# A change to a kernel

A Trainium2 kernel in raw Bass. Each change is traced through the code before it is run; then its result is given, and at the end why.

## The inputs

From the reference program:

~~~python
kernel_name = 'mk_gnn_preln_d4_gnn_r64_4281f3'
~~~

The reference program's inputs, by name, type and shape:

~~~text
x: float32 [100000, 64]
src: int32 [50000]
dst: int32 [50000]
edge_attr_16: float32 [50000, 16]
edge_type_4: int32 [50000]
edge_weight1: float32 [50000, 1]
node_type_2: int32 [100000]
L0_gnn_w1_l: float32 [64, 128]
L0_gnn_w1_r: float32 [64, 128]
L0_gnn_w1_e: float32 [1, 128]
L0_gnn_att1: float32 [8, 16]
L0_gnn_b1: float32 [128]
L0_gnn_w2_l: float32 [128, 128]
L0_gnn_w2_r: float32 [128, 128]
L0_gnn_w2_e: float32 [1, 128]
L0_gnn_att2: float32 [2, 64]
L0_gnn_b2: float32 [64]
L0_gnn_wc: float32 [64, 64]
L0_gnn_bc: float32 [64]
L0_gnn_ln_g: float32 [64]
L0_gnn_ln_b: float32 [64]
L0_gnn_wr: float32 [64, 64]
L0_gnn_br: float32 [64]
L0_gnn_lnr_g: float32 [64]
L0_gnn_lnr_b: float32 [64]
L1_gnn_W: float32 [64, 64]
L1_gnn_a: float32 [1, 128]
L2_gnn_weight: float32 [8, 64, 64]
L2_gnn_w_comp: float32 [16, 8]
L2_gnn_bias: float32 [1, 64]
L3_gnn_W_l: float32 [64, 64]
L3_gnn_b_l: float32 [64]
L3_gnn_W_r: float32 [64, 64]
L3_gnn_b_r: float32 [64]
L3_gnn_W_e: float32 [16, 64]
L3_gnn_att: float32 [4, 16]
L3_gnn_bias: float32 [64]
L3_gnn_gamma: float32 [64]
L3_gnn_beta: float32 [64]
~~~

## The kernel

This version passes the check below. Parts that the changes do not touch are left out, as marked.

~~~python
from contextlib import ExitStack
import concourse.bass as bass
from concourse import mybir
ALU = mybir.AluOpType
ACT = mybir.ActivationFunctionType
F32 = mybir.dt.float32
I32 = mybir.dt.int32
BF16 = mybir.dt.bfloat16
X = mybir.AxisListType.X
P = 128
N, D = 100000, 64
E = 50000
CH = 512
J = CH // P
NCH = -(-E // CH)
EP = NCH * CH
EF = EP // P
U = 2
NIT = NCH // U
SENT = EP - 1
BIG = 1.0e30
SKIP = 1 << 20
NTAB = -(-N // P)
EPS = 1e-5
SLOPE = 0.2
SORTED = 1 << (E - 1).bit_length()
SF = SORTED // P
SLAST = E - (P - 1) * EF
HALF = N // 2
# ... lines 30 to 36 stand in the diff
        self.eng, self.sem, self.per = eng, sem, per_step
    def at(self, it):
        self.base, self.n = it * self.per, 0
    def __call__(self, ins):
        self.n += 1
        ins.then_inc(self.sem, 1)
        self.eng.wait_ge(self.sem, self.base + self.n)
    def done(self):
        assert self.n == self.per, (self.n, self.per)
def steps(eng, body, last=NIT):
# ... lines 47 to 49 left out
def hold(eng, turn, *waits):
    for sem, value in waits:
        eng.wait_ge(sem, value)
        eng.sem_inc(turn, 1)
# ... lines 54 to 73 left out
def flow(eng, stages, total=NCH, slots=2, looped=True, alike=None):
    stages = [(s[0], s[1], total if len(s) < 3 else s[2]) for s in stages]
    lag = max(s for s, _, _ in stages)
    first = -(-(lag + slots) // slots) * slots
    last = (alike or total) // slots * slots
# ... lines 79 to 97 left out
def chunks_of(k, slots, total=NCH):
# ... lines 99 to 101 left out
class Mem:
# ... lines 103 to 110 left out
    def sb(self, name, shape, dt=F32):
        return self.ctx.enter_context(self.nc.sbuf_tensor(f"{self.tag}_{name}", shape, dt))
    def ps(self, name, shape, dt=F32):
        return self.ctx.enter_context(self.nc.psum_tensor(f"{self.tag}_{name}", shape, dt))
    def sem(self, name):
        self.semaphores.append(self.nc.alloc_semaphore(f"{self.tag}_{name}"))
        return self.semaphores[-1]
    def sems(self, name, n=U):
        return [self.sem(f"{name}{i}") for i in range(n)]
def prologue_block(nc, a, T, C):
    with ExitStack() as ctx:
        m = Mem(nc, ctx, "su")
        dstp = m.sb("dstp", [P, EF], I32)
        dstc = m.sb("dstc", [P, EF], I32)
        dstn = m.sb("dstn", [P, EF], I32)
        ewp = m.sb("ewp", [P, EF])
        etp = m.sb("etp", [P, EF], I32)
        fp = m.sb("fp", [P, EF])
        fc = m.sb("fc", [P, EF])
        fn = m.sb("fn", [P, EF])
        st = m.sb("st", [P, EF])
        keep = m.sb("keep", [P, EF])
        en = m.sb("en", [P, EF])
# ... lines 134 to 140 stand in the diff
        ones = m.sb("ones", [2, CH * 7])
        minus = m.sb("minus", [1, 1])
        beyond = m.sb("beyond", [1, EP - E], I32)
        ewb = [m.sb(f"ewb{i}", [P, EF], BF16) for i in range(3)]
# ... lines 145 to 151 stand in the diff
        counted = m.sb("counted", [P, EF], I32)
        s_ab, s_iota, s_p5, s_pe, s_end = (m.sem(x) for x in "ab iota p5 pe end".split())
        pw = m.ps("pw", [P, P])
# ... lines 155 to 159 left out
        s_ch, s_parts, s_wr = m.sem("ch"), m.sem("parts"), m.sem("wr")
        s_sc = m.sems("sc", 4)
        s_id = m.sem("id")
# ... lines 163 to 166 left out
        bits = m.sb("bits", [P, SF], I32)
# ... lines 168 to 173 left out
        s_sort, s_seed, s_cl, s_ld, s_tq, s_tp, s_tr, sorted_, s_so, s_ids = (
            m.sem(x) for x in "sort seed cl ld tq tp tr sorted so ids".split())
        lp = T["XL"].rearrange("n w -> (n w)").unsqueeze(1)
# ... lines 177 to 188 left out
            return out
        @block.vector
        def _(dve):
# ... lines 192 to 197 stand in the diff
            nc.vector.memset(beyond[:, :], SKIP)
            nc.vector.memset(ewp[:, :], 0.0)
            nc.vector.memset(etp[:, :], 0)
            nc.vector.memset(eap[:, :], 0.0)
            nc.vector.memset(ones[:, :], 1.0)
            for t, v in ((C["ident"], 0.0), (C["att1b"], 0.0),
# ... lines 204 to 209 stand in the diff
            nc.vector.tensor_copy(fp[:, :], dstp[:, :])
            nc.vector.tensor_copy(fc[:, :], dstc[:, :])
            nc.vector.tensor_copy(etf[:, :], etp[:, :])
            ch(nc.vector.tensor_copy(fn[:, :], dstn[:, :]))
            nc.vector.tensor_tensor(keep[:, :], fp[:, :], fc[:, :], ALU.is_equal)
# ... lines 215 to 230 stand in the diff
            ch(v.tensor_scalar(gray[:, :], place[:, :], 1, None, ALU.logical_shift_right))
            ch(v.tensor_tensor(gray[:, :], gray[:, :], place[:, :], ALU.bitwise_xor))
            dve.wait_ge(s_ld, 16 * 2)
            dve.wait_ge(pads, 1)
            ch(v.tensor_scalar(pay[0][:, :], srcs[:, :], -float(HALF), None, ALU.add))
            v.tensor_scalar(sign[:, :], pay[0][:, :], 0.0, None, ALU.is_lt)
            ch(v.tensor_scalar(pay[1][:, :], pay[0][:, :], -1.0, float(LEAST - 1), ALU.mult, ALU.add))
            ch(v.scalar_tensor_tensor(bits[:, :], pay[0][:, :], float(LEAST), pay[1][:, :], ALU.add, ALU.max))
# ... lines 239 to 244 left out
            def halves(t, d):
                by = t[:, :].rearrange("p (g two d) -> p g two d", two=2, d=d)
# ... lines 247 to 252 left out
            def exchange(cur, d):
                h_ = lambda t: t[:, :].rearrange("p (g d) -> p g d", d=d)
                (ka, kb), (pa, pb) = halves(key[cur], d), halves(pay[cur], d)
                nk, np_ = halves(key[1 - cur], d), halves(pay[1 - cur], d)
# ... lines 257 to 316 left out
            for q in range(2):
                v.tensor_scalar(C["relp"][:, q:q + 1], p5[:, :], float(4 * q), None, ALU.add)
# ... lines 319 to 323 left out
        def _(pool):
            nc.gpsimd.iota(pos[:, :], [[1, EF]], base=0, channel_multiplier=EF).then_inc(pl, 1)
            pool.wait_ge(pads, 1)
            nc.gpsimd.affine_select(out=C["ident"][:, :], in_=C["ident"][:, :], compare_op=ALU.not_equal, fill=1.0,
                                    base=0, pattern=[[-1, P]], channel_multiplier=1).then_inc(s_id, 1)
# ... lines 329 to 350 stand in the diff
                    sp.dma_start(dst[0:1, 1:EF], src[0:lo].unsqueeze(0)).then_inc(loads, 16)
                    sp.dma_start(dst[1:P - 1, :], src[lo:lo + (P - 2) * EF].rearrange("(p f) -> p f", f=EF)).then_inc(loads, 16)
                    left = E - lo - (P - 2) * EF
                    sp.dma_start(dst[P - 1:P, 0:left], src[E - left:E].unsqueeze(0)).then_inc(loads, 16)
                else:
                    full = (P - 1) * EF
                    s0 = -before
                    sp.dma_start(dst[0:P - 1, :], src[s0:s0 + full].rearrange("(p f) -> p f", f=EF)).then_inc(loads, 16)
                    left = E - s0 - full
                    sp.dma_start(dst[P - 1:P, 0:left], src[s0 + full:E].unsqueeze(0)).then_inc(loads, 16)
            padded(dstp, a["dst"], 1)
            padded(dstc, a["dst"])
# ... lines 363 to 377 stand in the diff
            for dram, sbt in ((T["SCAT"], scat), (T["POS"], pos), (T["LAST"], st),
                              (T["KEEP"], keep), (T["ENDM"], en), (T["ET"], etf)):
                sp.dma_start(full(dram), sbt[:, :]).then_inc(stores, 16)
                n += 16
            for row in range(9):
                sp.dma_start(full(T["EWP"][row]), ewb[row % 3][:, :]).then_inc(stores, 16)
                n += 16
            sp.dma_start(T["EA"][0:16, 0:E], a["edge_attr_t"]).then_inc(stores, 16)
            sp.dma_start(T["EA"][0:16, E:EP], eap[0:16, :]).then_inc(stores, 16)
            n += 32
            sp.dma_start(T["EA"][16:18, :].rearrange("a (b c) -> a b c", c=CH * 7),
                         ones[:, :].unsqueeze(1).to_broadcast([2, NCH // 7, CH * 7])).then_inc(stores, 16)
            n += 16
            sp.dma_start(T["RANK"][E:EP].unsqueeze(0), beyond[:, :]).then_inc(stores, 16)
            sp.dma_start(T["SSRC"][0:1].unsqueeze(0), minus[:, :]).then_inc(stores, 16)
# ... lines 393 to 397 left out
            sp.wait_ge(s_ch, 1 + PART_OPS)
            for l, name in enumerate(("we1p", "we2p")):
                for row in range(9):
                    sp.dma_start(C[name][row:row + 1, :], wparts[row // 3][0:1, l * P:(l + 1) * P]).then_inc(s_parts, 16)
            sp.wait_ge(s_parts, 16 * 18)
            sp.wait_ge(s_ids, 64)
            sp.wait_ge(stores, n)
        @block.scalar
        def _(act):
# ... lines 407 to 414 stand in the diff
                return 1
            loads_ += load(C["wz1"][0:64, :], a["L0_gnn_w1_l"])
            loads_ += load(C["wz1"][64:128, :], a["L0_gnn_w1_r"])
# ... lines 418 to 425 left out
            loads_ += load(C["we3"][16:17, 0:D], a["L3_gnn_b_l"].unsqueeze(0))
            loads_ += load(C["we3"][17:18, 0:D], a["L3_gnn_b_r"].unsqueeze(0))
            loads_ += load(C["b1"][:, :], a["L0_gnn_b1"].unsqueeze(1))
            loads_ += load(C["b2"][:, :], a["L0_gnn_b2"].unsqueeze(1))
# ... lines 430 to 448 left out
            for name, of, H, W in (("att1b", "L0_gnn_att1", 8, 16), ("att2b", "L0_gnn_att2", 2, 64), ("att3b", "L3_gnn_att", 4, 16)):
                for h in range(H):
                    loads_ += load(C[name][h * W:(h + 1) * W, h:h + 1], a[of][h].unsqueeze(1))
            for n, cur in enumerate(current_at_turns()):
                act.wait_ge(s_tp, n + 1)
                last = nc.scalar.activation(key[cur][:, :], bk[:, :], ACT.Copy)
                if n // 2 + 1 == len(turns):
                    last = nc.scalar.activation(pay[cur][:, :], bp[:, :], ACT.Copy)
                last.then_inc(s_tr, 1)
            act.wait_ge(wl, 16 * loads_)
# ... lines 459 to 464 stand in the diff
                for tile_, bank in ((key[cur], bk), (pay[cur], bp))[:2 if n // 2 + 1 == len(turns) else 1]:
                    for b in range(SF // P):
                        last = nc.tensor.transpose(bank[:, b * P:(b + 1) * P], tile_[:, b * P:(b + 1) * P], C["ident"][:, :])
                last.then_inc(s_tp, 1)
            pe.wait_ge(s_ab, 1)
            for q in range(2):
                nc.tensor.matmul(pw[:, q * D:(q + 1) * D], ab[:, q, :], C["w1"][:, :], start=True, stop=True)
            nc.tensor.transpose(pt[:, :], C["w1"][:, :], C["ident"][0:D, 0:D])
# ... lines 473 to 481 stand in the diff
    ch(v.tensor_copy(parts[0][:, :], x[:, :]))
    ch(v.tensor_tensor(rest[0][:, :], x[:, :], parts[0][:, :], ALU.subtract))
    ch(v.tensor_copy(parts[1][:, :], rest[0][:, :]))
    ch(v.tensor_tensor(rest[1][:, :], rest[0][:, :], parts[1][:, :], ALU.subtract))
    ch(v.tensor_copy(parts[2][:, :], rest[1][:, :]))
def positions_block(nc, T):
    with ExitStack() as ctx:
        m = Mem(nc, ctx, "po")
        full = lambda t: t.rearrange("(p f) -> p f", f=EF)
        kind = [m.sb(f"kind{i}", [P, EF], I32) for i in range(2)]
        et, ks, rel = (m.sb(x, [P, EF]) for x in ("et", "ks", "rel"))
        s_ld, s_done, s_st = (m.sem(x) for x in "ld done st".split())
# ... lines 494 to 503 left out
        def _(dve):
            v = nc.vector
            dve.wait_ge(s_ld, 48)
            v.tensor_copy(ks[:, :], kind[0][:, :])
            v.scalar_tensor_tensor(rel[:, :], kind[1][:, :], 4.0, et[:, :], ALU.mult, ALU.add).then_inc(s_done, 1)
LN_OPS = 9
ROOT_SEED = float(0x5F300000 + (1 << 23))
ROOT_SCALE = 1.10606751939365 / 4.0
ROOT_A, ROOT_B = (-0.9322618031379118, 1.8184306153336605), (-4.37773760592639, 5.608073367639728)
def row_moments(nc, x, bn):
# ... lines 514 to 523 stand in the diff
    ch(v.tensor_tensor(b3, b1, b1, ALU.mult))
    ch(v.scalar_tensor_tensor(b1, b3, 16.0, b2, ALU.mult, ALU.add))
    ch(v.tensor_scalar(b3.bitcast(I32), b1.bitcast(I32), -0.5, ROOT_SEED, ALU.mult, ALU.add))
    ch(v.tensor_tensor(b2, b3, b3, ALU.mult))
    ch(v.scalar_tensor_tensor(b1, b2, ROOT_SCALE, b1, ALU.mult, ALU.mult))
    v.scalar_tensor_tensor(b2, b1, ROOT_A[0], b1, ALU.add, ALU.mult)
    ch(v.scalar_tensor_tensor(y, b1, ROOT_B[0], b1, ALU.add, ALU.mult))
    ch(v.scalar_tensor_tensor(b3, b2, ROOT_A[1], b3, ALU.add, ALU.mult))
    ch(v.scalar_tensor_tensor(y, y, ROOT_B[1], b3, ALU.add, ALU.mult))
    v.scalar_tensor_tensor(bias, mean2, -0.5, y, ALU.mult, ALU.mult).then_inc(ready, 1)
def gat_block(nc, a, T, C, tag, H, R, wide):
    with ExitStack() as ctx:
        m = Mem(nc, ctx, tag)
        W = P if wide else D
        SL = 4
        L = 2 if wide else 3
        slots = range(SL)
        NE = 18 if tag == "g" else 9
        padded = tag == "g"
        xg = [m.sb(f"xg{k}", [P, J, 2, XW if tag == "a" else W]) for k in slots]
        ends = [m.sb(f"ends{k}", [P, CH]) for k in slots]
# ... lines 545 to 553 left out
        both = R < P
        if not both:
            den = [m.sb(f"den{k}", [P, CH]) for k in slots]
        recT = [m.sb(f"recT{k}", [P, J, H]) for k in slots]
        msg = m.sb("msg", [R, CH])
        num = [m.sb(f"num{k}", [P, CH]) for k in slots]
        if wide:
# ... lines 561 to 569 stand in the diff
        if tag == "g":
            em = [m.sb(f"em{k}", [P, J]) for k in slots]
            s_em = m.sems("em", SL)
# ... lines 573 to 575 left out
        s_g, s_xb, s_ext, s_ends, s_st, s_xst = (m.sems(x, SL) for x in "g xb ext ends st xst".split())
        s_ps = m.sem("ps")
        names = "gap sq bs bc ln hn hT h z zs zt xl s ed ex den rec sum o div oE turn pturn spturn clear chz ch1 ch3 ch4 tail at"
        S = {n: m.sem(n) for n in names.split()}
        block = ctx.enter_context(nc.Block())
        split = lambda t: t.rearrange("r (p j) -> r p j", j=J)
        table = T[{"a": "XL", "b": "H1", "g": "D3"}[tag]]
        NG = 16 * J * 2
# ... lines 584 to 586 left out
        def _(sp):
            def stored(n, k, q, old):
# ... lines 589 to 599 left out
            def segment_ends(n, k, q, old):
                if old:
                    hold(sp, S["spturn"], (S["ed"], n - SL + 1))
                sp.dma_start(ends[k][:, :], line(T["LAST"], n, P)).then_inc(s_ends[k], 16)
# ... lines 604 to 611 left out
            def keep_kinds(n, k, q, old):
                hold(sp, S["spturn"], (S["at"], n + 1))
                for i, name in enumerate(("KSRC", "KDST")):
                    sp.dma_start(words(T[name], n), kind[k][:, i, :]).then_inc(s_gst[k], 16)
# ... lines 616 to 626 left out
        def _(pool):
            def gather(n, k, q, old):
# ... lines 629 to 634 left out
                for i in range(2):
                    for j in range(J):
                        nc.gpsimd.indirect_dma_start(
                            xg[k][:, j, i, :], None, table,
                            bass.IndirectOffsetOnAxis(ap=C["at"][:, i, n * J + j:n * J + j + 1], axis=0)
                            ).then_inc(s_g[k], 16)
            flow(pool, [(0, gather)], slots=SL, looped=False)
        @block.vector
        def _(dve):
# ... lines 644 to 657 left out
            def norm(n, k, q, old):
                ch1.at(n)
                dve.wait_ge(s_g[k], NG * (q + 1))
# ... lines 661 to 664 left out
                if later(n):
                    dve.wait_ge(S["hn"], n)
# ... lines 667 to 681 left out
            def maximum(n, k, q, old):
                ch3.at(n)
                dve.wait_ge(S["s"], n + 1)
                dve.wait_ge(s_ends[k], 16 * (q + 1))
# ... lines 686 to 712 left out
            def quotients(n, k, q, old):
# ... lines 714 to 728 left out
                if tag == "a":
                    to, of = by_head(oE[k][:, :, :].rearrange("p j r -> p (j r)")), by_head(bO[:, :])
                    v.scalar_tensor_tensor(to, of, 0.0, bcast(rec, R // H), ALU.max, ALU.mult
                                           ).then_inc(S["oE"], 1)
                else:
# ... lines 734 to 737 left out
                    v.tensor_tensor(heads_of(oE[k][:, :, 0, :]), heads_of(of),
                                    recT[k][:, :, :].unsqueeze(3).to_broadcast([P, J, H, R // H]), ALU.mult
                                    ).then_inc(S["oE"], 1)
            if wide:
                stages = [(L, leaky), (L + 2, quotients), (L + 1, denominator), (L + 1, sums), (L, maximum)]
            else:
# ... lines 744 to 749 stand in the diff
                v.tensor_copy(C["bsum"][:, :], bB[:, 0:1].to_broadcast([P, P])).then_inc(S["bc"], 1)
                dve.wait_ge(S["bc"], 1)
        @block.scalar
# ... lines 753 to 773 stand in the diff
                    act.dma_start(rows(T["HN3"], n), hn[k][:, :, 1, :]).then_inc(s_xst[k], 16)
            def turned(n, k, q, old):
                act.wait_ge(S["hT"], n + 1)
                if old:
                    act.wait_ge(S["z"], n - SL + 1)
                if wide:
                    f(hT2[k][:, :], bT2[:, :], ACT.Copy)
                f(hT[k][:, :], bT[:, :], ACT.Copy).then_inc(S["h"], 1)
            def features(n, k, q, old):
# ... lines 783 to 785 left out
                if wide:
                    f(xl[k][:, :], bX[0:R, :], ACT.Copy).then_inc(S["xl"], 1)
                else:
                    f(xl[k][:, :], bZ[D:P, :] if tag == "g" else bX[:, :], ACT.Identity,
                      bias=C["bl3" if tag == "g" else "b1"][:, 0:1]).then_inc(S["xl"], 1)
            def values(n, k, q, old):
# ... lines 792 to 794 left out
                f(zt[k][0:R, :], bZ[0:R, :], ACT.Copy, scale=SLOPE).then_inc(S["zs"], 1)
            def exponents(n, k, q, old):
# ... lines 797 to 802 left out
                f(gap[:, 1, :], ed[k][:, :], ACT.Relu, scale=-1.0).then_inc(S["gap"], 1)
                act.wait_ge(S["gap"], n + 1)
                f(ex[k][:, :, :], gap[:, :, :], ACT.Exp, scale=-1.0).then_inc(S["ex"], 1)
# ... lines 806 to 812 left out
            if wide:
                stages = [(L - 1, features), (L - 2, turned), (L, exponents), (L + 2, results)]
            else:
                stages = [(L, values), (L, features), (L - 1, normed), (L - 1, turned), (L, exponents), (L + 2, results)]
# ... lines 817 to 821 left out
            if tag == "a":
                f(C["brow"][:, :], C["b1row"][:, :], ACT.Relu).then_inc(S["tail"], 1)
# ... lines 824 to 826 left out
            if tag == "b":
                f(C["brow"][:, 0:D], C["b1row"][:, 0:D], ACT.Copy, scale=0.0).then_inc(S["tail"], 1)
# ... lines 829 to 832 left out
        def _(pe):
# ... lines 834 to 837 left out
            def turn(n, k, q, old):
                if wide:
                    pe.wait_ge(s_g[k], NG * (q + 1))
                else:
                    pe.wait_ge(S["hn"], n + 1)
# ... lines 843 to 888 left out
            if wide:
                stages = [(L, scores), (L - 1, project), (L - 2, turn), (L + 1, results)]
            else:
                stages = [(L, project), (L, scores), (L - 1, turn), (L + 1, results)]
# ... lines 893 to 895 left out
def mlp_block(nc, T, C):
    with ExitStack() as ctx:
        m = Mem(nc, ctx, "m")
        SL = 4
        four, two = range(SL), range(2)
# ... lines 901 to 903 left out
        bn = m.sb("bn", [P, 2 * J, 6])
        sm = m.sb("sm", [P, 6, 2 * J])
# ... lines 906 to 912 left out
        s_hr, s_st = m.sems("hr", SL), m.sems("st", SL)
        s_th, s_h = m.sem("th"), m.sem("h")
        s_mm, s_xn, s_sc, s_g, s_bn = ([m.sem(f"{x}{l}") for l in two] for x in "mm xn sc g bn".split())
        s_t, s_gT, s_d1, s_one, s_pturn, s_f, s_chn = (m.sem(x) for x in "t gT d1 one pturn f chn".split())
        s_chs = [m.sem(f"chs{l}") for l in two]
        block = ctx.enter_context(nc.Block())
        gain = (("lng", "lnb"), ("lrg", "lrb"))
        at = [m.sb(f"at{k}", [P, J], I32) for k in four]
        place = [m.sb(f"place{k}", [P, J], I32) for k in four]
        s_at, s_rank, s_rturn, s_spturn = m.sems("at", SL), m.sems("rank", SL), m.sem("rturn"), m.sem("spturn")
# ... lines 923 to 945 left out
        def _(pe):
# ... lines 947 to 962 left out
            def turn(n, k, q, old):
# ... lines 964 to 979 left out
        def _(dve):
# ... lines 981 to 987 left out
            chn = Chain(dve, s_chn, LN_OPS)
            gains = [Chain(dve, s_chs[l], 1) for l in two]
            def moments(l):
                def fn(n, k, q, old):
                    dve.wait_ge(s_mm[l], n + 1)
                    row_moments(nc, pa[l][k % 2], bn[:, l * J:(l + 1) * J, :]).then_inc(s_bn[l], 1)
                    dve.wait_ge(s_bn[l], n + 1)
                return fn
            def factors(n, k, q, old):
                chn.at(n)
                whole = not isinstance(n, int)
                if later(n):
                    dve.wait_ge(s_xn[0], n if whole else min(n, NCH))
# ... lines 1001 to 1004 left out
            def scale(l):
                gb, bb = (C[x][:, :].unsqueeze(1).to_broadcast([P, J, D]) for x in gain[l])
                def fn(n, k, q, old):
                    gains[l].at(n)
                    dve.wait_ge(s_xn[l], n + 1)
                    if old:
                        dve.wait_ge(s_g[l], n - SL + 1)
# ... lines 1012 to 1015 left out
            def add(n, k, q, old):
                dve.wait_ge(s_g[1], n + 1)
# ... lines 1018 to 1023 left out
        def _(act):
            f = nc.scalar.activation
            def inputs(n, k, q, old):
# ... lines 1027 to 1030 left out
            def normed(l):
                def fn(n, k, q, old):
# ... lines 1033 to 1035 left out
                    for j in range(J):
                        last = f(xn[l][k][:, j, :], pa[l][k % 2][:, j, :], ACT.Identity,
                                 bias=sm[:, 5, l * J + j:l * J + j + 1], scale=sm[:, 4, l * J + j:l * J + j + 1])
# ... lines 1039 to 1059 left out
def logit_block(nc, T, C):
    with ExitStack() as ctx:
        m = Mem(nc, ctx, "l")
        SL = 4
        K = 8
        NB = EP // (P * K)
        slots = range(SL)
# ... lines 1067 to 1070 left out
        hn = [m.sb(f"hn{k}", [P, 2, K, D]) for k in slots]
        pr = m.sb("pr", [P, 2, K, D])
        st = [m.sb(f"st{k}", [P, 2, K]) for k in slots]
        bn = m.sb("bn", [P, 2 * K, 6])
        sm = m.sb("sm", [P, 6, 2 * K])
        s_ix, s_g, s_ld, s_hs, s_es = (m.sems(x, SL) for x in "ix g ld hs es".split())
        s_xs, s_f, s_hn, s_e, s_ch, s_che, s_turn = (m.sem(x) for x in "xs f hn e ch che turn".split())
        block = ctx.enter_context(nc.Block())
        NG = 16 * K
# ... lines 1080 to 1103 left out
        def _(dve):
            v = nc.vector
            ch, che = Chain(dve, s_ch, 1 + LN_OPS), Chain(dve, s_che, 1)
# ... lines 1107 to 1156 left out
def pairs_block(nc, T, C, e):
    with ExitStack() as ctx:
        m = Mem(nc, ctx, "pr")
        full = lambda t: t.rearrange("(p f) -> p f", f=EF)
        s, t, own, to, raw = (m.sb(x, [P, EF]) for x in "s t own to raw".split())
        col = m.sb("col", [P, 2])
        row = m.sb("row", [1, 2, P])
# ... lines 1164 to 1167 left out
        s_ld, s_st, s_ch, s_col, s_row, s_carry, s_cin = (m.sem(x) for x in "ld st ch col row carry cin".split())
# ... lines 1169 to 1205 left out
def permute_block(nc, T, C, tag, index, value, out):
    with ExitStack() as ctx:
        m = Mem(nc, ctx, tag)
        SL = 4
        at = m.sb("at", [P, EF], I32)
        atf, near, part, col = (m.sb(x, [P, EF]) for x in "atf near part col".split())
# ... lines 1212 to 1253 left out
        row = m.sb("row", [1, 2, P])
# ... lines 1255 to 1288 left out
            ch(v.tensor_scalar(B["last"][:, :], B["nlast"][:, :], -1.0, BIG, ALU.add, ALU.mult))
# ... lines 1290 to 1354 left out
        split = lambda t: t.rearrange("r (p j) -> r p j", j=J)
# ... lines 1356 to 1429 left out
def relation_block(nc, T, C):
    with ExitStack() as ctx:
# ... lines 1432 to 1434 left out
        G = 2 * J
        four, two = range(SL), range(2)
# ... lines 1437 to 1440 left out
        hn = [m.sb(f"hn{k}", [P, 2, J, 2, D]) for k in four]
# ... lines 1442 to 1450 left out
        bn = m.sb("bn", [P, G, 6])
        sm = m.sb("sm", [P, 6, G])
        by_kind = m.sb("bykind", [P, 2, 2, G])
        b_turn = m.ps("turn", [P, CH])
# ... lines 1455 to 1457 left out
        s_g, s_xb = (m.sems(x, SL) for x in "g xb".split())
        s_rl, s_kp, s_d2, s_st = (m.sems(x, 2) for x in "rl kp d2 st".split())
        s_xs, s_n, s_f, s_hn, s_t, s_h, s_v, s_sel, s_m, s_ag, s_b, s_o, s_ch, s_cho, s_turn, s_end, s_pturn = (
            m.sem(x) for x in "xs n f hn t h v sel m ag b o ch cho turn end pturn".split())
        block = ctx.enter_context(nc.Block())
        split = lambda t: t.rearrange("r (p j) -> r p j", j=J)
# ... lines 1464 to 1498 left out
        def _(dve):
# ... lines 1500 to 1505 left out
            b2 = C["bias2"][:, :].unsqueeze(1).to_broadcast([P, G, D])
# ... lines 1507 to 1557 left out
        def _(pe):
            def turn(n, k, q, old):
# ... lines 1560 to 1595 left out
        def _(act):
            f = nc.scalar.activation
            def normed(n, k, q, old):
# ... lines 1599 to 1601 left out
                for g in range(G):
                    for c in two:
                        last = f(hn[k][:, g // J, g % J, c, :], xs[k][:, g // J, g % J, :], ACT.Relu,
                                 bias=by_kind[:, c, 1, g:g + 1], scale=by_kind[:, c, 0, g:g + 1])
# ... lines 1606 to 1636 left out
def batch_block(nc, T, C):
    with ExitStack() as ctx:
# ... lines 1639 to 1641 left out
        s_ch, s_pe = m.sem("ch"), m.sem("pe")
# ... lines 1643 to 1647 left out
        def _(dve):
# ... lines 1649 to 1652 left out
            mean, ex2, var, y, t1, t2 = (t[:, i, :] for i in range(6))
# ... lines 1654 to 1667 left out
def finish_block(nc, a, T, out, C):
    G = 20
# ... lines 1670 to 1672 left out
    NT = NF + 1
    SL = 3
    GR = 2
    NG = NCH // GR
# ... lines 1677 to 1681 left out
    with ExitStack() as ctx:
        m = Mem(nc, ctx, "n")
        slots = range(SL)
        x, h = ([m.sb(f"{name}{k}", [P, G, D]) for k in slots] for name in "x h".split())
        bn = m.sb("bn", [P, G, 6])
        sm = m.sb("sm", [P, 6, G])
        yo = m.sb("yo", [P, NCH * J, D])
        he, xe = ([m.sb(f"{name}{k}", [P, WIDE * J, D]) for k in slots] for name in "he xe".split())
        ends = m.sb("ends", [NG, J], I32)
        need = m.sb("need", [NG, 1], I32)
        at = C["at"][:, 0, :]
        s_ld, s_st, s_lo = m.sems("ld", SL), m.sems("st", SL), m.sems("lo", SL)
        s_sc = m.sems("sc", 4)
        s_ends, s_need, s_x3, s_f, s_h, s_t, s_gl, s_y, s_ch, s_to, s_cho, s_go, s_yo, s_stored, s_turn = (
            m.sem(q) for q in "ends need x3 f h t gl y ch to cho go yo stored turn".split())
# ... lines 1697 to 1700 left out
        def chunks(dram, s):
            lo, hi = of_step(s)
            return dram[lo * CH:hi * CH, :].rearrange("(n p j) d -> p n (j d)", p=P, j=J)
        def of(tile_, s):
            lo, hi = of_step(s)
            return tile_[:, 0:(hi - lo) * J, :]
        def results_of(s):
            lo, hi = of_step(s)
# ... lines 1709 to 1712 left out
        def _(sp):
# ... lines 1714 to 1716 left out
            def edges(s):
# ... lines 1718 to 1720 left out
                for dst, src in ((results_of(s), T["AG"]), (of(he[k], s), T["HN3"]), (of(xe[k], s), T["X3"])):
                    sp.dma_start(by_chunk_(dst), chunks(src, s)).then_inc(s_lo[k], 16)
            whole = (NG - 1) * GR * CH
            sp.dma_start(ends[0:NG - 1, :], a["dst"][0:whole].rearrange("(g c) -> g c", c=GR * CH)[:, GR * CH - J:GR * CH]
                         ).then_inc(s_ends, 16)
            sp.dma_start(ends[NG - 1:NG, :], a["dst"][E - J:E].unsqueeze(0)).then_inc(s_ends, 16)
            sp.dma_start(at.rearrange("p (n j) -> p n j", j=J), by_chunk(T["SCAT"])).then_inc(s_ends, 16)
# ... lines 1728 to 1738 left out
        def _(pe):
            for n in range(NT):
                pe.wait_ge(s_st[n % SL], 16 * (n // SL + 1))
                pe.sem_inc(s_stored, 1)
        @block.vector
        def _(dve):
            v = nc.vector
            ch, cho = Chain(dve, s_ch, LN_OPS + 1), Chain(dve, s_cho, 2)
            dve.wait_ge(s_ends, 48)
            v.tensor_scalar(need[:, :], ends[:, J - 1:J], 1.0 / NR, 1.01, ALU.mult, ALU.add).then_inc(s_need, 1)
            def edge_sums(s):
                lo, hi = of_step(s)
# ... lines 1751 to 1760 left out
            def batch(n):
                k, np_ = n % SL, parts(n)
                dve.wait_ge(s_h, n + 1)
                v.tensor_tensor(h[k][0:np_, :, :], h[k][0:np_, :, :], bc("k0", np_, G), ALU.add).then_inc(s_t, 1)
            def norm(n):
                k, np_ = n % SL, parts(n)
                ch.at(n)
                dve.wait_ge(s_ld[k], 16 * (n // SL + 1))
                v.tensor_tensor(x[k][0:np_, :, :], x[k][0:np_, :, :], bc("c3", np_, G), ALU.add).then_inc(s_x3, 1)
# ... lines 1770 to 1775 left out
            def result(n):
                k, np_ = n % SL, parts(n)
                dve.wait_ge(s_gl, n + 1)
                v.tensor_tensor(h[k][0:np_, :, :], h[k][0:np_, :, :], x[k][0:np_, :, :], ALU.add).then_inc(s_y, 1)
# ... lines 1780 to 1790 left out
        def _(act):
# ... lines 1792 to 1795 left out
            def gelu(n):
                k, np_ = n % SL, parts(n)
                act.wait_ge(s_t, n + 1)
                f(h[k][0:np_, :, :], h[k][0:np_, :, :], ACT.Gelu).then_inc(s_gl, 1)
            def normed(n):
                k, np_ = n % SL, parts(n)
# ... lines 1802 to 1804 left out
                for g in range(G):
                    last = f(h[k][0:np_, g, :], x[k][0:np_, g, :], ACT.Relu,
                             bias=sm[0:np_, 5, g:g + 1], scale=sm[0:np_, 4, g:g + 1])
# ... lines 1808 to 1816 left out
        def _(pool):
            pool.wait_ge(s_ends, 48)
            pool.wait_ge(s_need, 1)
            for g in range(NG):
                tiles = pool.value_load(need[g:g + 1, 0:1], min_val=1, max_val=NT)
                hold(pool, s_turn, (s_stored, tiles))
                for c in range(GR * g, GR * (g + 1)):
                    pool.wait_ge(s_yo, step_of(c) + 1)
                    for j in range(c * J, (c + 1) * J):
                        nc.gpsimd.indirect_dma_start(
                            out, bass.IndirectOffsetOnAxis(ap=C["at"][:, 0, j:j + 1], axis=0), yo[:, j, :], None,
                            bounds_check=N - 1, oob_is_err=False).then_inc(s_sc[c % 4], 16)
            for k in range(4):
                pool.wait_ge(s_sc[k], 16 * J * chunks_of(k, 4))
            pool.wait_ge(s_stored, NT)
# ... lines 1832 to 1838 left out
    T = {}
    def table(name, shape, dt=F32):
        T[name] = nc.dram_tensor(f"t_{name}", shape, dt, kind="Internal").ap()
# ... lines 1842 to 1861 left out
        C = {name: m.sb(name, shape) for name, shape in (
            ("ident", [P, P]), ("att1r", [P, P]), ("att2r", [P, P]), ("att3r", [P, P]), ("att1b", [P, 8]),
            ("att2b", [P, 2]), ("att3b", [P, 4]), ("ones_row", [1, P]), ("wz1", [P, P]), ("we1", [1, P]),
            ("wl2", [P, P]), ("wr2", [P, P]), ("we2", [1, P]), ("wz3", [P, P]), ("we3", [P, P]), ("b1", [P, 1]),
            ("b2", [D, 1]),
            ("b1row", [1, P]), ("brow", [1, P]), ("cstk", [P, D]), ("ones_sq", [P, P]),
# ... lines 1868 to 1873 left out
        C["at"] = m.sb("at", [P, 2, EF], I32)
# ... lines 1875 to 1886 left out
def kernel(**inputs):
    import numpy as _np
    import concourse.bacc as _bacc
    from concourse import mybir as _mybir
    from concourse.bass_utils import run_bass_kernel_spmd as _run
    nc = _bacc.Bacc("TRN2", target_bir_lowering=False, num_devices=1)
    inputs = dict(inputs)
# ... lines 1894 to 1900 stand in the diff
        v = _np.ascontiguousarray(inputs[name])
        arrays[f"in_{name}"] = v
        args[name] = nc.dram_tensor(f"in_{name}", v.shape, _mybir.dt.from_np(v.dtype), kind="ExternalInput").ap()
    out = nc.dram_tensor("out", (N, D), F32, kind="ExternalOutput").ap()
# ... lines 1905 to 1907 left out
~~~

## The check

Each version is built for the chip and then run in the instruction-level simulator with its race detector on. The run must end, and the outputs must be finite and agree with the reference within bounds. A version can fail by a data race, a semaphore race, a deadlock, NaN or inf, wrong values, a read of memory that it has not written, or a refusal by the build. The simulator fills memory that was never written with NaN and refuses most reads of bytes that still belong to an earlier tile.

## Change 1, to the kernel above

~~~diff
--- before.py
+++ after.py
@@ -30,7 +30,12 @@
 LOWBITS = SORTED.bit_length() - 2
 LEAST = 1 << (23 - LOWBITS)
 NONE = HALF + 60000 - LEAST
-XW = D + 2
+XW = D + 4
+TG = 20
+TR = P * TG
+TF = N // TR
+TP = (N - TF * TR) // TG
+NTILES = TF + 1
 FAR = 1 << 23
 class Chain:
     def __init__(self, eng, sem, per_step):
@@ -134,7 +139,17 @@
         t1 = m.sb("t1", [P, EF])
         scat = m.sb("scat", [P, EF], I32)
         scatx = m.sb("scatx", [P, EF], I32)
-        t2 = m.sb("t2", [P, EF])
+        dnow = m.sb("dnow", [P, EF], I32)
+        dnext = m.sb("dnext", [P, EF], I32)
+        fnow, fnext, far = (m.sb(q, [P, EF]) for q in "fnow fnext far".split())
+        posx = m.sb("posx", [P, EF], I32)
+        nodes = [m.sb(f"nodes{i}", [P, TG, XW]) for i in range(3)]
+        nbn = m.sb("nbn", [P, TG, 6])
+        nsm = m.sb("nsm", [P, 4, TG])
+        ends = m.sb("ends", [NCH // 2, J], I32)
+        need = m.sb("need", [NCH // 2, 1], I32)
+        s_nl, s_ns = m.sems("nl", 3), m.sems("ns", 3)
+        s_ends, s_need, s_row, s_stored, s_nch, s_turn, s_edge = (m.sem(q) for q in "ends need row stored nch turn edge".split())
         etf = m.sb("etf", [P, EF])
         pos = m.sb("pos", [P, EF], I32)
         eap = m.sb("eap", [18, EP - E])
@@ -145,7 +160,7 @@
         rest = [m.sb(f"rest{i}", [P, EF]) for i in range(2)]
         pads, loads, stores = m.sem("pads"), m.sem("loads"), m.sem("stores")
         cst, dv, pl = m.sem("cst"), m.sem("dv"), m.sem("pl")
-        wl, xlc = m.sem("wl"), m.sem("xlc")
+        wl = m.sem("wl")
         ab = m.sb("ab", [D, 2, P])
         pi = m.sb("pi", [P, 1], I32)
         p5 = m.sb("p5", [P, 1], I32)
@@ -192,6 +207,8 @@
             nc.vector.memset(dstp[:, :], N + 1)
             nc.vector.memset(dstc[:, :], N)
             nc.vector.memset(dstn[:, :], N)
+            nc.vector.memset(dnow[:, :], N)
+            nc.vector.memset(dnext[:, :], N + 1)
             nc.vector.memset(C["at"][:, 0, EF - J:EF], 0)
             nc.vector.memset(C["at"][:, 1, EF - J:EF], N - 1)
             nc.vector.memset(srcs[:, :], NONE)
@@ -204,6 +221,26 @@
                          (C["att2b"], 0.0), (C["att3b"], 0.0), (C["cstk"], 0.0), (C["ones_sq"], 1.0), (C["wz3"], 0.0), (C["we3"], 0.0), (C["wca"], 0.0), (C["wra"], 0.0), (C["w1t"], 0.0), (minus, -1.0)):
                 nc.vector.memset(t[:, :], v)
             nc.vector.memset(C["ones_row"][:, :], 1.0).then_inc(pads, 1)
+            chn = Chain(dve, s_nch, LN_OPS + 1)
+            che = Chain(dve, s_edge, 0)
+            che.at(0)
+            dve.wait_ge(s_ends, 16 * 7)
+            v = nc.vector
+            v.tensor_copy(fnow[:, :], dnow[:, :])
+            che(v.tensor_copy(fnext[:, :], dnext[:, :]))
+            che(v.tensor_tensor(fnext[:, :], fnext[:, :], fnow[:, :], ALU.is_equal))
+            che(v.tensor_scalar(far[:, :], fnow[:, :], float(XW), float(D + 3), ALU.mult, ALU.add))
+            che(v.scalar_tensor_tensor(far[:, :], fnext[:, :], float(FAR), far[:, :], ALU.mult, ALU.add))
+            v.tensor_copy(scatx[:, :], far[:, :])
+            v.tensor_scalar(need[:, :], ends[:, J - 1:J], 1.0 / TR, 1.01, ALU.mult, ALU.add).then_inc(s_need, 1)
+            for n in range(NTILES):
+                k, np_ = n % 3, TP if n == TF else P
+                chn.at(n)
+                dve.wait_ge(s_nl[k], 16 * (n // 3 + 1))
+                chn(row_moments(nc, nodes[k][0:np_, :, 0:D], nbn[0:np_, :, :]))
+                norm_factors(nc, chn, nbn[0:np_, :, :], nsm[0:np_, :, :], s_row,
+                             nodes[k][0:np_, :, D:D + 2].rearrange("p g w -> p w g"))
+                chn.done()
             dve.wait_ge(loads, 16 * 11)
             ch = Chain(dve, dv, 99)
             ch.at(0)
@@ -215,16 +252,12 @@
             ch(nc.vector.tensor_tensor(en[:, :], fn[:, :], fc[:, :], ALU.is_equal))
             nc.vector.tensor_copy(C["same"][:, :], en[:, :])
             nc.vector.tensor_scalar(st[:, :], en[:, :], -1.0, BIG, ALU.add, ALU.mult)
-            nc.vector.scalar_tensor_tensor(t1[:, :], en[:, :], float(SKIP), fc[:, :], ALU.mult, ALU.add)
-            ch(nc.vector.tensor_scalar(t2[:, :], fc[:, :], float(XW), float(D + 1), ALU.mult, ALU.add))
-            ch(nc.vector.scalar_tensor_tensor(t2[:, :], en[:, :], float(FAR), t2[:, :], ALU.mult, ALU.add))
-            nc.vector.tensor_copy(scatx[:, :], t2[:, :])
+            ch(nc.vector.scalar_tensor_tensor(t1[:, :], en[:, :], float(SKIP), fc[:, :], ALU.mult, ALU.add))
             ch(nc.vector.tensor_copy(scat[:, :], t1[:, :]))
             nc.vector.tensor_scalar(en[:, :], en[:, :], -1.0, 1.0, ALU.mult, ALU.add)
             ch(nc.vector.tensor_scalar(t1[:, :], fc[:, :], float(N) - 0.5, None, ALU.is_lt))
             ch(nc.vector.tensor_tensor(en[:, :], en[:, :], t1[:, :], ALU.mult))
             three_parts(nc, ch, ewp, ewb, rest)
-            v = nc.vector
             ch = Chain(dve, s_sort, 0)
             ch.at(0)
             dve.wait_ge(s_seed, 1)
@@ -329,22 +362,44 @@
             nc.gpsimd.iota(place[:, :], [[1, SF]], base=0, channel_multiplier=SF).then_inc(s_seed, 1)
             nc.gpsimd.iota(counted[:, :], [[1, EF]], base=0, channel_multiplier=0)
             nc.gpsimd.iota(pi[:, :], [[1, 1]], base=0, channel_multiplier=1).then_inc(s_iota, 1)
-            pool.wait_ge(pl, 1)
-            pool.wait_ge(dv, 5)
-            pool.wait_ge(xlc, 16 * 10)
+            nc.gpsimd.iota(posx[:, :], [[CH, NCH], [1, J]], base=0, channel_multiplier=J).then_inc(pl, 1)
+            pool.wait_ge(pl, 2)
+            pool.wait_ge(s_need, 1)
             for b in range(EF // 8):
                 k = b % 4
+                tiles = pool.value_load(need[b:b + 1, 0:1], min_val=1, max_val=NTILES)
+                hold(pool, s_turn, (s_stored, tiles))
                 if b >= 4:
                     pool.wait_ge(s_sc[k], 16 * 8 * (b // 4))
                 for f in range(8 * b, 8 * b + 8):
                     nc.gpsimd.indirect_dma_start(lp, bass.IndirectOffsetOnAxis(ap=scatx[:, f:f + 1], axis=0),
-                                                 pos[:, f:f + 1].bitcast(F32), None, bounds_check=N * XW - 1,
+                                                 posx[:, f:f + 1].bitcast(F32), None, bounds_check=N * XW - 1,
                                                  oob_is_err=False).then_inc(s_sc[k], 16)
             for k in range(4):
                 pool.wait_ge(s_sc[k], 16 * 8 * chunks_of(k, 4, EF // 8))
+            pool.wait_ge(s_stored, NTILES)
+        def tile_rows(dram, n):
+            return dram[n * TR:n * TR + (TP if n == TF else P) * TG, :].rearrange("(p g) w -> p g w", g=TG)
         @block.sync
         def _(sp):
+            def load_nodes(n):
+                sp.dma_start(nodes[n % 3][0:TP if n == TF else P, :, :], tile_rows(a["nodes"], n)).then_inc(s_nl[n % 3], 16)
+            for n in range(3):
+                load_nodes(n)
             sp.wait_ge(pads, 1)
+            whole = (NCH - 1) * CH
+            for t, lo in ((dnow, 0), (dnext, 1)):
+                sp.dma_start(t[:, 0:EF - J].rearrange("p (n j) -> p n j", j=J),
+                             a["dst"][lo:lo + whole].rearrange("(n p j) -> p n j", p=P, j=J)).then_inc(s_ends, 16)
+                left = (E - lo - whole) // J
+                sp.dma_start(t[0:left, EF - J:EF], a["dst"][lo + whole:lo + whole + left * J].rearrange("(p j) -> p j", j=J)
+                             ).then_inc(s_ends, 16)
+                if lo:
+                    sp.dma_start(t[left:left + 1, EF - J:EF - lo], a["dst"][lo + whole + left * J:E].unsqueeze(0)).then_inc(s_ends, 16)
+            two = 2 * CH
+            last = E // two * two
+            sp.dma_start(ends[0:NCH // 2 - 1, :], a["dst"][0:last].rearrange("(g c) -> g c", c=two)[:, two - J:two]).then_inc(s_ends, 16)
+            sp.dma_start(ends[NCH // 2 - 1:NCH // 2, :], a["dst"][E - J:E].unsqueeze(0)).then_inc(s_ends, 16)
             def padded(dst, src, before=0):
                 lo = EF - before
                 if before == 1:
@@ -363,15 +418,18 @@
             padded(dstn, a["dst"], -1)
             padded(ewp, a["edge_weight1"].rearrange("e a -> (e a)"))
             padded(etp, a["edge_type_4"])
-            for c in range(0, 10, 2):
-                sp.dma_start(wide_rows(T["XL"], c), wide_rows(a["nodes"], c)).then_inc(xlc, 16)
-            whole = (NCH - 1) * CH
+            for n in range(NTILES):
+                sp.wait_ge(s_row, n + 1)
+                sp.dma_start(tile_rows(T["XL"], n), nodes[n % 3][0:TP if n == TF else P, :, :]).then_inc(s_ns[n % 3], 16)
+                if n + 3 < NTILES:
+                    sp.wait_ge(s_ns[n % 3], 16 * (n // 3 + 1))
+                    load_nodes(n + 3)
             for i, name in enumerate(("src", "dst")):
                 sp.dma_start(C["at"][:, i, 0:EF - J].rearrange("p (n j) -> p n j", j=J),
                              a[name][0:whole].rearrange("(n p j) -> p n j", p=P, j=J)).then_inc(s_ids, 16)
                 sp.dma_start(C["at"][0:(E - whole) // J, i, EF - J:EF],
                              a[name][whole:E].rearrange("(p j) -> p j", j=J)).then_inc(s_ids, 16)
-            sp.wait_ge(dv, 7 + PART_OPS)
+            sp.wait_ge(dv, 6 + PART_OPS)
             sp.wait_ge(pl, 1)
             full = lambda t: t.rearrange("(p f) -> p f", f=EF)
             n = 0
@@ -407,8 +465,6 @@
             act.wait_ge(pads, 1)
             act.dma_start(srcs[0:full, :], a["src"][0:full * SF].rearrange("(p f) -> p f", f=SF)).then_inc(s_ld, 16)
             act.dma_start(srcs[full:full + 1, 0:E - full * SF], a["src"][full * SF:E].unsqueeze(0)).then_inc(s_ld, 16)
-            for c in range(1, 10, 2):
-                act.dma_start(wide_rows(T["XL"], c), wide_rows(a["nodes"], c)).then_inc(xlc, 16)
             loads_ = 0
             def load(dst, src):
                 act.dma_start(dst, src).then_inc(wl, 16)
@@ -459,6 +515,9 @@
             act.sem_inc(s_wr, 1)
         @block.tensor
         def _(pe):
+            for n in range(NTILES):
+                pe.wait_ge(s_ns[n % 3], 16 * (n // 3 + 1))
+                pe.sem_inc(s_stored, 1)
             pe.wait_ge(s_id, 1)
             for n, cur in enumerate(current_at_turns()):
                 pe.wait_ge(s_tq, n + 1)
@@ -473,9 +532,6 @@
             for q in range(2):
                 last = nc.tensor.transpose(pf[:, q, :], C["wflat"][:, q, :, :].rearrange("p c i -> p (c i)"), C["ident"][:, :])
             last.then_inc(s_pe, 1)
-def wide_rows(dram, c):
-    part = N * XW // 10
-    return dram.rearrange("n w -> (n w)")[c * part:(c + 1) * part].rearrange("(r w) -> r w", r=800)
 PART_OPS = 5
 def three_parts(nc, ch, x, parts, rest):
     v = nc.vector
@@ -514,10 +570,11 @@
     for g in range(x.shape[1]):
         last = nc.vector.bn_stats(bn[:, g, :], x[:, g, :])
     return last
-def norm_factors(nc, ch, bn, sm, ready):
+def norm_factors(nc, ch, bn, sm, ready, to=None):
     v = nc.vector
     me, ve, mo, vo = (bn[:, :, i] for i in (1, 2, 4, 5))
-    mean2, b1, b2, b3, y, bias = (sm[:, i, :] for i in range(6))
+    mean2, b1, b2, b3 = (sm[:, i, :] for i in range(4))
+    y, bias = (sm[:, i, :] for i in (4, 5)) if to is None else (to[:, i, :] for i in range(2))
     v.tensor_tensor(mean2, me, mo, ALU.add)
     v.scalar_tensor_tensor(b2, ve, D * EPS, vo, ALU.add, ALU.add)
     ch(v.tensor_tensor(b1, me, mo, ALU.subtract))
@@ -561,9 +618,10 @@
             heads = [m.sb(f"heads{k}", [P, J, H, D]) for k in slots]
         oE = [m.sb(f"oE{k}", [P, J, 2, R] if tag == "g" else [P, J, D if wide else R]) for k in slots]
         if not wide:
+            hn = [m.sb(f"hn{k}", [P, J, 2, D]) for k in slots]
+        if tag == "g":
             bn = m.sb("bn", [P, J * 2, 6])
             sm = m.sb("sm", [P, 6, J * 2])
-            hn = [m.sb(f"hn{k}", [P, J, 2, D]) for k in slots]
         if tag == "a":
             kind = [m.sb(f"kind{k}", [P, 2, J], I32) for k in slots]
             s_gst = m.sems("gst", SL)
@@ -744,6 +802,8 @@
                 stages = [(L, leaky), (L + 2, quotients), (L + 1, sums), (L, maximum), (L - 2, norm)]
                 if not both:
                     stages.insert(2, (L + 1, denominator))
+                if tag == "a":
+                    stages.pop()
             flow(dve, stages, slots=SL)
             if tag == "g":
                 dve.wait_ge(S["bs"], NCH)
@@ -753,21 +813,25 @@
         def _(act):
             f = nc.scalar.activation
             def normed(n, k, q, old):
-                act.wait_ge(S["ln"], n + 1)
+                if tag == "a":
+                    act.wait_ge(s_g[k], NG * (q + 1))
+                else:
+                    act.wait_ge(S["ln"], n + 1)
                 if old:
                     act.wait_ge(S["hT"], n - SL + 1)
                     if tag == "g":
                         act.wait_ge(s_xst[k], NXST * q)
                 for g in range(2 * J):
-                    last = f(hn[k][:, g // 2, g % 2, :], xg[k][:, g // 2, g % 2, 0:D], ACT.Relu,
-                             bias=sm[:, 5, g:g + 1], scale=sm[:, 4, g:g + 1])
+                    row = xg[k][:, g // 2, g % 2, :]
+                    scale, shift = (row[:, D:D + 1], row[:, D + 1:D + 2]) if tag == "a" else (sm[:, 4, g:g + 1], sm[:, 5, g:g + 1])
+                    last = f(hn[k][:, g // 2, g % 2, :], row[:, 0:D], ACT.Relu, bias=shift, scale=scale)
                 last.then_inc(S["hn"], 1)
                 if tag == "a":
                     if old:
                         act.wait_ge(s_gst[k], 32 * q)
                     both = lambda w: xg[k][:, :, :, w].rearrange("p j s -> p s j").bitcast(I32)
-                    f(kind[k][:, :, :], both(D), ACT.Copy)
-                    f(C["at"][:, :, n * J:(n + 1) * J], both(D + 1), ACT.Copy).then_inc(S["at"], 1)
+                    f(kind[k][:, :, :], both(D + 2), ACT.Copy)
+                    f(C["at"][:, :, n * J:(n + 1) * J], both(D + 3), ACT.Copy).then_inc(S["at"], 1)
                 if tag == "g":
                     act.wait_ge(S["hn"], n + 1)
                     act.dma_start(rows(T["X3"], n), xg[k][:, :, 1, :]).then_inc(s_xst[k], 16)
@@ -1894,7 +1958,8 @@
     inputs["edge_attr_t"] = _np.asarray(inputs["edge_attr_16"]).T
     kinds = _np.asarray(inputs["node_type_2"]).astype(_np.int32).view(_np.float32)
     ends = _np.full(N, SENT, _np.int32).view(_np.float32)
-    inputs["nodes"] = _np.concatenate([_np.asarray(inputs["x"]), kinds[:, None], ends[:, None]], axis=1)
+    room = _np.zeros((N, 2), _np.float32)
+    inputs["nodes"] = _np.concatenate([_np.asarray(inputs["x"]), room, kinds[:, None], ends[:, None]], axis=1)
     inputs["w_comp_t"] = _np.asarray(inputs["L2_gnn_w_comp"]).T
     arrays, args = {}, {}
     for name in _INS:
~~~

### Trace

1. The hunks in order:
 - Constants: `XW` 66 to 68; `TG`=20, `TR`=2560, `TF`=39, `TP`=8, `NTILES`=40.
 - Prologue buffers: `t2` goes; `dnow`, `dnext`, `fnow`, `fnext`, `far`, `posx`, `nodes` x3, `nbn`, `nsm`, `ends`, `need` and new semaphores arrive; `xlc` goes.
 - DVE: two memsets, an edge chain `che`, a 40-tile norm loop; the `t2` operations go.
 - Pool: `posx` iota, `pl` 2, a per-batch `hold`, `posx` as scatter source.
 - SP: node loads, edge loads, tile stores; `dv` 7 becomes 6.
 - ACT: odd `wide_rows` copies go. PE: forwards `s_ns` to `s_stored`.
 - `norm_factors`: optional `to`.
 - GAT: tag "a" loses `bn`, `sm` and stage `norm`; `normed` reads scale and shift from the row; columns D+2, D+3.
 - Host: two zero columns.

2. Tile geometry. 39*2560 = 99840, leaving 160 rows, 8 partitions of 20. `tile_rows(…, 39)` covers 99840 to 100000, so the 40 tiles cover the table. `nodes` is [128, 20, 68], matching "(p g) w -> p g w". Growth is about 16320 + 800 + 7840 bytes per partition in the prologue, whose visible tensors are around 100 KiB. The 208 KiB limit is far. In GAT "a", `xg` gains 256 bytes and loses 384 from `bn` and `sm`.

3. Could the node slots race? SP loads tiles 0, 1, 2 into slots 0, 1, 2. DVE waits `s_nl[k]` at 16*(n//3+1). For n=0 it runs `bn_stats`, then the factors, and the last operation, on `bias`, increments `s_row`. SP waits `s_row` n+1, stores, waits `s_ns[0]` >= 16, then loads tile 3. Tile 20 (slot 2): `s_nl[2]` >= 112, and its load followed the completed store of 17. The last, 39, is slot 0: 16*14 = 224; no reload follows since 42 >= 40. Each semaphore has one DMA in flight at a time, which satisfies the Trainium skill's DMA warning about shared semaphores. `y` is complete before `bias` because `ch(…y…)` waits on it. Slot reuse holds.

4. Does the chain count match? In `norm_factors` the chained operations are b1, b3, b1, b3, b2, b1, y, b3, y: nine, equal to `LN_OPS`. With the chained `row_moments` that makes ten, the `per_step` of `LN_OPS + 1`, so `done()` holds. At tile 1 the base is 10.
 Is the unchained `bias` read of `mean2` exposed to tile 1's write of `mean2`? Between them stands a wait on `bn_stats`, a later instruction of the same queue; the Trainium skill calls the VectorE queue strict FIFO, and the following wait holds until that later instruction has completed. `nbn` is not read by `bias`. `nsm` has four rows, and only mean2, b1, b2, b3 live there; `y` and `bias` go to `to`, two columns of stride 68, legal for fp32. All starts are partition 0.

5. Edge loads. `s_ends` target 7*16: dnow two DMAs, dnext three, `ends` two, which is seven. For dnow, left = 336//4 = 84 rows. For dnext, left = 335//4 = 83 rows up to element 49997, and row 83 takes three elements, 49997 to 49999. The remaining entry keeps N+1 from the memset, so the final edge differs from its successor. Unloaded pads have N against N+1. The memsets precede `pads`, and SP waits on `pads` before these DMAs. Every byte read is written.

6. Index values. `far` = dst*68 + 67, at most 6799999 for a real node, equal to the bound `N*XW - 1`; a pad gives 6800067, out of bounds and dropped. Adding FAR gives at least 8388608, dropped, and at most about 15.2 million, below 2^24, so fp32 is exact. `posx[p, 4n+j]` = 512n + 4p + j is the same layout as `dnow`. Column 67 is the last-edge field that the host fills with SENT and that `both(D + 3)` reads; kinds stand in 66, read by `both(D + 2)`. Columns 64 and 65 are scale and shift. The layout agrees everywhere visible.

7. Does a scatter precede the store of its row? Batch b covers columns 8b to 8b+7, chunks 2b and 2b+1, edges 1024b to 1024b+1023. `ends[g]` column 3 is dst[1024g+1023] for 48 rows; row 48 is dst[E-1]. `need` = dst/2560 + 1.01, which on truncation or rounding is at least dst//2560 + 1; the maximum, 40.07, gives 40, within `max_val`. This presumes ordered dst, which the last-of-run comparison and the finish block's `need` also presume. `s_stored` counts tiles in order, since PE waits on `s_ns` for 0, 1, 2 onwards. Pool holds until `s_stored >= tiles`, so the store has landed. `scatx` precedes the `need` operation on the same FIFO queue, whose completion raises `s_need`.

8. `pl` now receives two increments, and SP still waits for 1, meaning `pos`. Could `posx` meet it first? The GpSimd queue is strict FIFO by the Trainium skill, and `pos` is issued first. Pool itself waits for 2 before the DMA reads `posx`.

9. Deadlock. PE waits on stores before `s_id` and the sort turns; stores need DVE's tile loop, which needs only SP loads and `s_ends`. SP reaches the tile loop without waiting for PE or Pool. DVE reaches the sort after tile 39. No cycle. `whole` is now defined earlier and still serves the `C["at"]` loads.

10. The `dv` count: fn 1, en 2, t1 3, scat 4, t1 5, en 6, plus five parts, so 6 + PART_OPS is the full count. No printed wait still names `dv` 5 or `xlc`.

11. GAT "a". `stages.pop()` removes the last entry, which is `norm`; the `denominator` insert at index 2 leaves it last. `ln` is then never raised, but `normed` waits `s_g[k]` at NG*(q+1) instead. Gather reuse of `xg` stands in lines 629 to 634, which are left out; any wait there that already covered ACT's reads covers the new scalar reads, issued no later than the `at` copy. `row[:, D:D+1]` is an fp32 [P,1] SBUF operand, legal for ACTIVATE scale and bias.

12. Nothing visible fails. The riskiest access is the scatter into XL while later tiles are still being stored; `hold(pool, s_turn, (s_stored, tiles))` closes it. The remaining doubt lies in left-out lines using `XW`, `ln` or the old columns. The forecast is a pass.

Verdict before the run: it passes the check (chance of passing: 83 in 100).

### Result

The version passed the check. It also gave the right result on a Trainium2 chip.

## Why change 1 passed

A near version failed with a data race:

~~~text
RaceCondition: Single-core race (core 0)
READ(su_t1) without proper synchronization with prior op WRITE(su_t1) which is DVE instruction #1362, but this READ is only synchronized with DVE instructions through #1359.
Prior Instruction I-1861 : DVE TensorScalarPtr out=[dt.float32@su_t1_set:[[392, 128], [1, 392]]] in=[dt.float32@su_en_set:[[392, 128], [1, 392]], 1048576, dt.float32@su_fc_set:[[392, 128], [1, 392]]] op0=AluOpType.mult reverse0=False op1=AluOpType.add reverse1=False apply_transpose=False is_tensor_scalar_addr=False is_scalar_tensor_tensor=True is_tensor_tensor_scan=False negate_second_output=False 
[cut]
~~~

From that version to this one:

~~~diff
--- before.py
+++ after.py
@@ -253,5 +253,5 @@
             nc.vector.tensor_copy(C["same"][:, :], en[:, :])
             nc.vector.tensor_scalar(st[:, :], en[:, :], -1.0, BIG, ALU.add, ALU.mult)
-            nc.vector.scalar_tensor_tensor(t1[:, :], en[:, :], float(SKIP), fc[:, :], ALU.mult, ALU.add)
+            ch(nc.vector.scalar_tensor_tensor(t1[:, :], en[:, :], float(SKIP), fc[:, :], ALU.mult, ALU.add))
             ch(nc.vector.tensor_copy(scat[:, :], t1[:, :]))
             nc.vector.tensor_scalar(en[:, :], en[:, :], -1.0, 1.0, ALU.mult, ALU.add)
@@ -430,5 +430,5 @@
                 sp.dma_start(C["at"][0:(E - whole) // J, i, EF - J:EF],
                              a[name][whole:E].rearrange("(p j) -> p j", j=J)).then_inc(s_ids, 16)
-            sp.wait_ge(dv, 5 + PART_OPS)
+            sp.wait_ge(dv, 6 + PART_OPS)
             sp.wait_ge(pl, 1)
             full = lambda t: t.rearrange("(p f) -> p f", f=EF)
~~~

The easiest break was the value handed from `t1` to `scat`. Before the change, the unchained `scalar_tensor_tensor` into `t1` was followed by two chained `t2` operations. Waiting for those later instructions on the same queue also covered the `t1` write before `scat` read it.

The change deletes both `t2` operations, so the `t1` write now stands directly before `ch(nc.vector.tensor_copy(scat[:, :], t1[:, :]))`. What keeps it right is the new chain in `ch(nc.vector.scalar_tensor_tensor(t1[:, :], en[:, :], float(SKIP), fc[:, :], ALU.mult, ALU.add))`.

The near version lacks that chain. Its message names a write of `su_t1` with the constant 1048576, which is `SKIP`. That write is DVE instruction #1362, and the read is synchronized only through #1359. Two unchained operations, into `C["same"]` and `st`, fit between. The reader is cut from the message; it is likely the `scat` copy.

The rule comes from the message and from the Trainium skill's VectorE page: program order, even with the DRAIN, does not make a same-engine read-after-write safe.

The added chain raises the `dv` total by one, so SP's wait moves from `5 + PART_OPS` to `6 + PART_OPS`.

The trace in hindsight. The forecast was right. Step 10 came nearest: its count "fn 1, en 2, t1 3, scat 4, t1 5, en 6" recounts to six and, with five parts, matches `6 + PART_OPS`. It counted the `t1` chain without asking what the deleted `t2` waits had protected, so the risk shown by the near version was never tested. Step 12 named the scatter into XL instead; step 7's `hold` does order it.

Step 11 rested on left-out gather lines, step 2's "around 100 KiB" was an estimate, and step 7 presumed ordered dst. For the tested inputs, the pass settles the doubt in step 12 about unseen uses of `XW`, `ln` and the old columns.

To carry over. When a change deletes chained VectorE operations, check whether their waits also covered an earlier unchained write that a later operation on the same engine reads, and recount every wait on that chain's semaphore.
